# Pipeline fill: the first group's four x loads all issued at the start, and the opening group's q projection moved to its own PSUM bank

A Trainium2 kernel in raw Bass, reviewed for correctness before it was run.

## The reference

~~~python
import numpy as np
import jax
import jax.numpy as jnp
def _softmax(x, axis=-1):
    return jax.nn.softmax(x, axis=axis)
def _gelu(x):
    return jax.nn.gelu(x, approximate=True)
def _silu(x):
    return jax.nn.silu(x)
def _sigmoid(x):
    return jax.nn.sigmoid(x)
def _layernorm(x, axis=-1, eps=1e-05):
    m = jnp.mean(x, axis=axis, keepdims=True)
    v = jnp.var(x, axis=axis, keepdims=True)
    return (x - m) / jnp.sqrt(v + eps)
def _scatter_add(tgt, idx, src, axis=0):
    return tgt.at[idx].add(src)
def _segment_sum(src, seg, n):
    return jax.ops.segment_sum(src, seg, n)
kernel_name = 'mk_adj_preln_d1_adj_r2_506873'
def setup_inputs(seed: int=0):
    np.random.seed(seed)
    _w = jnp.asarray
    def _rec_inputs():
        import jax
        import jax.numpy as jnp
        _gk = jax.random.key(seed)
        x = -0.000125 + 0.9999 * jax.random.normal(jax.random.fold_in(_gk, 1), (64, 128, 512), jnp.float32)
        _w = (1.0 + jnp.arange(128, dtype=jnp.float32)) ** (-0.5)
        _w = _w / _w.mean()
        _pij = jnp.clip(0.03125 * _w[:, None] * _w[None, :], 0.0, 1.0)
        _a = jax.random.uniform(jax.random.fold_in(_gk, 2), (128, 128)) < _pij
        adj = _a.astype(jnp.int32)
        return (x, adj)
    x, adj = _rec_inputs()
    def _L0_gnn_setup():
        import jax, jax.numpy as jnp
        import numpy as np
        B, N, E, H = (64, 256, 512, 16)
        DH = E // H
        key = jax.random.key(seed)
        ks = jax.random.split(key, 5)
        x = jax.random.normal(ks[0], (B, N, E), dtype=jnp.float32)
        Wqkv = jax.random.normal(ks[1], (E, 3 * E), dtype=jnp.float32) * 0.02
        bqkv = jnp.zeros((3 * E,), dtype=jnp.float32)
        Wproj = jax.random.normal(ks[2], (E, E), dtype=jnp.float32) * 0.02
        bproj = jnp.zeros((E,), dtype=jnp.float32)
        adj = jax.random.randint(ks[3], (N, N), 0, 2, dtype=jnp.int32)
        return {'x': x, 'Wqkv': Wqkv, 'bqkv': bqkv, 'Wproj': Wproj, 'bproj': bproj, 'adj': adj}
    _L0_gnn_all = _L0_gnn_setup()
    _L0_gnn_in = {k: v for k, v in _L0_gnn_all.items() if k in ('Wqkv', 'bqkv', 'Wproj', 'bproj')}
    del _L0_gnn_all
    return {'x': x, 'adj': adj, 'L0_gnn_Wqkv': _L0_gnn_in['Wqkv'], 'L0_gnn_bqkv': _L0_gnn_in['bqkv'], 'L0_gnn_Wproj': _L0_gnn_in['Wproj'], 'L0_gnn_bproj': _L0_gnn_in['bproj']}
def reference(x, adj, L0_gnn_Wqkv, L0_gnn_bqkv, L0_gnn_Wproj, L0_gnn_bproj):
    import jax
    import jax.numpy as jnp
    def _L0_gnn_ref(x, Wqkv, bqkv, Wproj, bproj, adj):
        import jax, jax.numpy as jnp
        import numpy as np
        B, N, E, H = (64, 256, 512, 16)
        DH = E // H
        b, n, e = x.shape
        h, dh = (H, e // H)
        qkv = (x @ Wqkv + bqkv).reshape(b, n, 3, h, dh)
        qkv = jnp.transpose(qkv, (2, 0, 3, 1, 4))
        q, k, v = (qkv[0], qkv[1], qkv[2])
        mask = adj + jnp.eye(n, dtype=adj.dtype) > 0
        scale = 1.0 / jnp.sqrt(jnp.asarray(dh, dtype=x.dtype))
        scores = jnp.einsum('bhnd,bhmd->bhnm', q, k) * scale
        scores = jnp.where(mask[None, None], scores, jnp.finfo(scores.dtype).min)
        attn = jax.nn.softmax(scores, axis=-1)
        y = jnp.einsum('bhnm,bhmd->bhnd', attn, v)
        y = jnp.transpose(y, (0, 2, 1, 3)).reshape(b, n, e)
        return y @ Wproj + bproj
    h = jnp.maximum(_layernorm(x, axis=-1), 0.0)
    x = x + _L0_gnn_ref(h, L0_gnn_Wqkv, L0_gnn_bqkv, L0_gnn_Wproj, L0_gnn_bproj, adj)
    return x
_drawn_inputs = setup_inputs
def setup_inputs(seed=0):
    import zlib
    import numpy as np
    out = dict(_drawn_inputs(seed))
    spreads = {'L0_gnn_bqkv': (0.0, 0.1), 'L0_gnn_bproj': (0.0, 0.1)}
    factors = {}
    for name, (base, spread) in spreads.items():
        noise = np.random.default_rng([zlib.crc32(name.encode()), seed]).standard_normal(out[name].shape)
        drawn = base * np.exp(spread * noise) if base else spread * noise
        out[name] = jnp.asarray(drawn.astype(out[name].dtype))
    for name, factor in factors.items():
        out[name] = (out[name] * factor).astype(out[name].dtype)
    return out
~~~

## The kernel before

This version passed the check below.

~~~python
from contextlib import ExitStack
import concourse.bass as bass
from concourse import mybir
F32 = mybir.dt.float32
F32R = mybir.dt.float32r
I32 = mybir.dt.int32
ALU = mybir.AluOpType
ACT = mybir.ActivationFunctionType
AX_X = mybir.AxisListType.X
P = 128
HEADS = 16
EPS = 1e-5
MASKED = -(2.0 ** 126)
GROUP = 4
QUADRANT = 32
UNROLL = 2
def wait(engine, semaphore, value):
    if isinstance(value, int) and value <= 0:
        return
    engine.wait_ge(semaphore, value)
def graph_attention_block(nc, x, adj, w_qkv, b_qk_columns, b_v, w_proj, b_proj, out):
    BATCHES, N, E = x.shape
    GROUPS = BATCHES // GROUP
    CHUNKS = E // P
    HPC = HEADS // CHUNKS
    DH = E // HEADS
    SCALE = float(DH) ** -0.5
    assert N == P and DH == QUADRANT and CHUNKS == GROUP and GROUPS % UNROLL == 0
    with ExitStack() as ctx:
        def sb(name, shape, dt=F32):
            return ctx.enter_context(nc.sbuf_tensor(name, shape, dt))
        def bank(name):
            return ctx.enter_context(nc.psum_tensor(name, [P, 512], F32))
        def sem(name):
            return ctx.enter_context(nc.semaphore(name))
        wqkv_hi = sb("wqkv_hi", [P, CHUNKS, 3 * E], F32R)
        wqkv_lo = sb("wqkv_lo", [P, CHUNKS, 3 * E], F32R)
        wproj_hi = sb("wproj_hi", [P, CHUNKS, E], F32R)
        wproj_lo = sb("wproj_lo", [P, CHUNKS, E], F32R)
        bqk = sb("bqk", [P, 2 * CHUNKS])
        bv_rows = sb("bv_rows", [P, E])
        bproj_rows = sb("bproj_rows", [P, E])
        identity = sb("identity", [P, P])
        mask_bias = sb("mask_bias", [P, P])
        minus_half = sb("minus_half", [P, 1])
        x_in = sb("x_in", [P, 2, E])
        stats = sb("stats", [P, 6])
        mean_var = sb("mean_var", [P, 2, 2])
        var_eps = sb("var_eps", [P, 2, 1])
        rstd = sb("rstd", [P, 2, 1])
        normed = sb("normed", [P, E])
        ht_hi = sb("ht_hi", [P, 2, CHUNKS, GROUP * N], F32R)
        ht_lo = sb("ht_lo", [P, 2, CHUNKS, GROUP * N], F32R)
        qt_hi = sb("qt_hi", [P, 2, CHUNKS, GROUP * N], F32R)
        qt_lo = sb("qt_lo", [P, 2, CHUNKS, GROUP * N], F32R)
        kt = sb("kt", [P, 2, CHUNKS, GROUP * N])
        v = sb("v", [P, 2 * GROUP, E])
        kdiag_hi = sb("kdiag_hi", [P, CHUNKS, HPC * N], F32R)
        kdiag_lo = sb("kdiag_lo", [P, CHUNKS, HPC * N], F32R)
        probs = sb("probs", [P, CHUNKS, HPC * N])
        row_max = sb("row_max", [P, HEADS])
        neg_max = sb("neg_max", [P, HEADS])
        row_sum = sb("row_sum", [P, HEADS])
        inv_sum = sb("inv_sum", [P, HEADS])
        pt = sb("pt", [P, 2, HPC * N])
        yt_hi = sb("yt_hi", [P, CHUNKS, N], F32R)
        yt_lo = sb("yt_lo", [P, CHUNKS, N], F32R)
        residual = sb("residual", [P, 2, E])
        ps_scores = [bank("ps_scores0"), bank("ps_scores1")]
        ps_pt = [bank("ps_pt0"), bank("ps_pt1")]
        ps_qk = bank("ps_qk")
        ps_vo = bank("ps_vo")
        ps_ht = bank("ps_ht")
        ps_yt = bank("ps_yt")
        x_loaded = [sem("x_loaded0"), sem("x_loaded1")]
        res_loaded = [sem("res_loaded0"), sem("res_loaded1")]
        stored = [sem("stored0"), sem("stored1")]
        consts_loaded = sem("consts_loaded")
        w_loaded = [sem("w_k_loaded"), sem("w_q_loaded"), sem("w_v_loaded"), sem("w_proj_loaded")]
        zeroed = sem("zeroed")
        identity_ready = sem("identity_ready")
        mask_step = sem("mask_step")
        w_hi_ready = sem("w_hi_ready")
        w_ready = sem("w_ready")
        stats_ready = sem("stats_ready")
        moments_ready = sem("moments_ready")
        eps_added = sem("eps_added")
        rstd_ready = sem("rstd_ready")
        normed_ready = sem("normed_ready")
        ht_in_psum = sem("ht_in_psum")
        ht_hi_ready = sem("ht_hi_ready")
        ht_ready = sem("ht_ready")
        k_in_psum = sem("k_in_psum")
        kt_ready = sem("kt_ready")
        q_in_psum = sem("q_in_psum")
        q_hi_ready = sem("q_hi_ready")
        q_ready = sem("q_ready")
        v_in_psum = sem("v_in_psum")
        v_ready = sem("v_ready")
        kdiag_hi_ready = sem("kdiag_hi_ready")
        kdiag_ready = sem("kdiag_ready")
        scores_in_psum = sem("scores_in_psum")
        scores_masked = sem("scores_masked")
        max_ready = sem("max_ready")
        neg_max_ready = sem("neg_max_ready")
        exp_ready = sem("exp_ready")
        inv_sum_ready = sem("inv_sum_ready")
        probs_ready = sem("probs_ready")
        pt_in_psum = sem("pt_in_psum")
        pt_ready = sem("pt_ready")
        pv_done = sem("pv_done")
        yt_hi_ready = sem("yt_hi_ready")
        yt_ready = sem("yt_ready")
        proj_in_psum = sem("proj_in_psum")
        res_biased = sem("res_biased")
        out_ready = sem("out_ready")
        def part(w, n):
            return w[:, :, n * E:(n + 1) * E]
        weights = [
            (v[:, 0:GROUP, :], part(wqkv_hi, 1), part(wqkv_lo, 1)),
            (v[:, GROUP:2 * GROUP, :], part(wqkv_hi, 0), part(wqkv_lo, 0)),
            (kt[:, 1, :, :], part(wqkv_hi, 2), part(wqkv_lo, 2)),
            (probs[:, :, :], wproj_hi[:, :, :], wproj_lo[:, :, :]),
        ]
        W_K, W_Q, W_V, W_PROJ = range(4)
        adj_int = pt[:, 0, 0:P].bitcast(I32)
        def by_head(tile):
            return tile.rearrange("p (h n) -> p h n", h=HPC)
        def pipeline(engine, step):
            first, last = 3, GROUPS - 1
            turns = (last - first + 1) // UNROLL
            for i in range(first):
                for t in range(GROUP):
                    step(i, t, i % 2, i < GROUPS, 1 <= i, 2 <= i, i == 2 and t == 0)
            with engine.Fori(first, first + turns * UNROLL, UNROLL) as base:
                for u in range(UNROLL):
                    for t in range(GROUP):
                        step(base + u, t, (first + u) % 2, True, True, True, False)
            for i in range(first + turns * UNROLL, GROUPS + 2):
                for t in range(GROUP):
                    step(i, t, i % 2, i < GROUPS, i <= GROUPS, True, False)
        def has_next(i, t):
            return not isinstance(i, int) or 0 <= 4 * (i - 2) + t + 1 < BATCHES
        block = ctx.enter_context(nc.Block())
        @block.sync
        def _(sp):
            def load_x(f, slot):
                wait(sp, normed_ready, f - 1)
                sp.dma_start(x_in[:, slot, :], x[bass.ds(f, 1)].rearrange("b n e -> (b n) e")).then_inc(x_loaded[slot], 16)
            def store(b, slot):
                sp.wait_ge(out_ready, b + 1)
                sp.dma_start(out[bass.ds(b, 1)].rearrange("b n e -> (b n) e"), residual[:, slot, :]).then_inc(stored[slot], 16)
            def load_weights(n):
                source = w_proj if n == W_PROJ else w_qkv[:, (E, 0, 2 * E)[n]:(2 * E, E, 3 * E)[n]]
                sp.dma_start(weights[n][0], source.rearrange("(k p) n -> p k n", p=P)).then_inc(w_loaded[n], 16)
            load_x(0, 0)
            load_x(1, 1)
            load_weights(W_K)
            load_weights(W_Q)
            sp.dma_start(adj_int, adj).then_inc(consts_loaded, 16)
            sp.dma_start(bqk[:, :], b_qk_columns).then_inc(consts_loaded, 16)
            sp.dma_start(bv_rows[:, :], b_v.to_broadcast([P, E])).then_inc(consts_loaded, 16)
            sp.dma_start(bproj_rows[:, :], b_proj.to_broadcast([P, E])).then_inc(consts_loaded, 16)
            load_weights(W_V)
            load_weights(W_PROJ)
            def step(i, t, par, front, middle, attention, opening):
                slot = t % 2
                if front and not (isinstance(i, int) and i == 0 and t < 2):
                    load_x(4 * i + t, slot)
                if attention:
                    a = 4 * (i - 2) + t
                    earlier = isinstance(i, int) and i == 2 and t < 2
                    if not earlier:
                        store(a - 2, slot)
                        sp.wait_ge(stored[slot], 16 * (2 * (i - 2) + t // 2))
                    sp.dma_start(residual[:, slot, :], x[bass.ds(a, 1)].rearrange("b n e -> (b n) e")).then_inc(res_loaded[slot], 16)
            pipeline(sp, step)
            for b in (BATCHES - 2, BATCHES - 1):
                store(b, b % 2)
            for slot in range(2):
                sp.wait_ge(stored[slot], 16 * (BATCHES // 2))
        @block.gpsimd
        def _(pool):
            nc.gpsimd.memset(identity[:, :], 0.0).then_inc(zeroed, 1)
            nc.gpsimd.memset(minus_half[:, :], -0.5).then_inc(zeroed, 1)
            pool.wait_ge(zeroed, 2)
            nc.gpsimd.affine_select(out=identity[:, :], in_=identity[:, :], compare_op=ALU.not_equal, fill=1.0, base=0,
                                    pattern=[[-1, P]], channel_multiplier=1).then_inc(identity_ready, 1)
            nc.gpsimd.memset(kdiag_hi[:, :, :].bitcast(F32), 0.0).then_inc(zeroed, 1)
            nc.gpsimd.memset(kdiag_lo[:, :, :].bitcast(F32), 0.0).then_inc(zeroed, 1)
            def inverse_std(f, slot):
                pool.wait_ge(eps_added, f + 1)
                nc.gpsimd.tensor_tensor(rstd[:, slot, :], var_eps[:, slot, :], minus_half[:, :], ALU.pow).then_inc(rstd_ready, 1)
            def normalise_probs(a, c):
                pool.wait_ge(inv_sum_ready, 4 * a + c + 1)
                heads = slice(HPC * c, HPC * (c + 1))
                nc.gpsimd.tensor_tensor(by_head(probs[:, c, :]), by_head(probs[:, c, :]),
                                        inv_sum[:, heads].unsqueeze(2).to_broadcast([P, HPC, N]),
                                        ALU.mult).then_inc(probs_ready, 1)
            def step(i, t, par, front, middle, attention, opening):
                a = 4 * (i - 2) + t
                if attention:
                    slot = t % 2
                    pool.wait_ge(res_loaded[slot], 16 * (2 * (i - 2) + t // 2 + 1))
                    pool.wait_ge(consts_loaded, 64)
                    nc.gpsimd.tensor_tensor(residual[:, slot, :], residual[:, slot, :], bproj_rows[:, :],
                                            ALU.add).then_inc(res_biased, 1)
                    normalise_probs(a, 0)
                if front:
                    inverse_std(4 * i + t, t % 2)
                if attention:
                    normalise_probs(a, 1)
                    normalise_probs(a, 2)
                    normalise_probs(a, 3)
            pipeline(pool, step)
        @block.scalar
        def _(act):
            def split_high(n):
                act.wait_ge(w_loaded[n], 16)
                stage, high, _ = weights[n]
                nc.scalar.activation(high, stage, ACT.Copy).then_inc(w_hi_ready, 1)
            def exp_chunk(a, c):
                act.wait_ge(neg_max_ready, 4 * a + c + 1)
                for h in range(HPC * c, HPC * (c + 1)):
                    tile = probs[:, c, N * (h % HPC):N * (h % HPC + 1)]
                    last = nc.scalar.activation(tile, tile, ACT.Exp, bias=neg_max[:, h:h + 1], accum_out=row_sum[:, h:h + 1])
                last.then_inc(exp_ready, 1)
            def pt_chunk(a, c):
                act.wait_ge(pt_in_psum, 4 * a + c + 1)
                wait(act, pv_done, 4 * a + c - 1)
                nc.scalar.activation(pt[:, c % 2, :], ps_pt[c % 2][:, :], ACT.Copy).then_inc(pt_ready, 1)
            def step(i, t, par, front, middle, attention, opening):
                f, m, a = 4 * i + t, 4 * (i - 1) + t, 4 * (i - 2) + t
                if attention:
                    exp_chunk(a, 0)
                if middle:
                    if isinstance(i, int) and i == 1 and t == 0:
                        act.wait_ge(consts_loaded, 64)
                    act.wait_ge(k_in_psum, m + 1)
                    wait(act, kdiag_ready, 16 * (i - 2))
                    nc.scalar.activation(kt[:, 1 - par, t, :], ps_qk[:, :], ACT.Identity,
                                         bias=bqk[:, CHUNKS + t:CHUNKS + t + 1]).then_inc(kt_ready, 1)
                if attention:
                    exp_chunk(a, 1)
                    exp_chunk(a, 2)
                    exp_chunk(a, 3)
                    pt_chunk(a, 0)
                if middle:
                    act.wait_ge(q_in_psum, m + 1)
                    wait(act, scores_in_psum, 16 * (i - 2))
                    nc.scalar.activation(qt_hi[:, 1 - par, t, :], ps_qk[:, :], ACT.Identity,
                                         bias=bqk[:, t:t + 1]).then_inc(q_hi_ready, 1)
                if attention:
                    pt_chunk(a, 1)
                    pt_chunk(a, 2)
                    pt_chunk(a, 3)
                if front:
                    act.wait_ge(ht_in_psum, f + 1)
                    wait(act, v_in_psum, 4 * (i - 1))
                    nc.scalar.activation(ht_hi[:, par, :, N * t:N * (t + 1)], ps_ht[:, :].rearrange("p (k n) -> p k n", k=CHUNKS),
                                         ACT.Relu).then_inc(ht_hi_ready, 1)
                if attention:
                    act.wait_ge(pv_done, 4 * (a + 1))
                    wait(act, proj_in_psum, a)
                    nc.scalar.activation(yt_hi[:, :, :], ps_yt[:, :].rearrange("p (c n) -> p c n", c=CHUNKS),
                                         ACT.Copy).then_inc(yt_hi_ready, 1)
                if isinstance(i, int) and (i, t) in ((0, 0), (0, 1), (0, 3), (1, 0)):
                    split_high({(0, 0): W_K, (0, 1): W_Q, (0, 3): W_V, (1, 0): W_PROJ}[i, t])
            pipeline(act, step)
        @block.vector
        def _(dve):
            def row_stats(slot, loads):
                dve.wait_ge(x_loaded[slot], 16 * loads)
                nc.vector.bn_stats(stats[:, :], x_in[:, slot, :]).then_inc(stats_ready, 1)
            def moments(f, slot):
                nc.vector.bn_aggr(mean_var[:, slot, :], stats[:, :]).then_inc(moments_ready, 1)
                dve.wait_ge(moments_ready, f + 1)
                nc.vector.tensor_scalar(var_eps[:, slot, :], mean_var[:, slot, 1:2], EPS, None, ALU.add).then_inc(eps_added, 1)
            def normalise(f, slot):
                dve.wait_ge(rstd_ready, f + 1)
                wait(dve, ht_in_psum, f)
                nc.vector.tensor_scalar(normed[:, :], x_in[:, slot, :], mean_var[:, slot, 0:1], rstd[:, slot, :],
                                        ALU.subtract, ALU.mult).then_inc(normed_ready, 1)
            def split_low(n):
                dve.wait_ge(w_hi_ready, n + 1)
                stage, high, low = weights[n]
                nc.vector.tensor_tensor(low, stage, high.bitcast(F32), ALU.subtract).then_inc(w_ready, 1)
            def keep_v(m, i, t, par):
                dve.wait_ge(v_in_psum, m + 1)
                wait(dve, pv_done, 16 * (i - 2))
                nc.vector.tensor_tensor(v[:, GROUP * (1 - par) + t, :], ps_vo[:, :], bv_rows[:, :], ALU.add).then_inc(v_ready, 1)
            def low_ht(f, t, par):
                dve.wait_ge(ht_hi_ready, f + 1)
                nc.vector.scalar_tensor_tensor(out=ht_lo[:, par, :, N * t:N * (t + 1)],
                                               in0=ps_ht[:, :].rearrange("p (k n) -> p k n", k=CHUNKS), scalar=0.0,
                                               in1=ht_hi[:, par, :, N * t:N * (t + 1)].bitcast(F32),
                                               op0=ALU.max, op1=ALU.subtract).then_inc(ht_ready, 1)
            def make_mask():
                dve.wait_ge(consts_loaded, 64)
                dve.wait_ge(identity_ready, 1)
                nc.vector.tensor_tensor(mask_bias[:, :], adj_int, identity[:, :], ALU.add).then_inc(mask_step, 1)
                dve.wait_ge(mask_step, 1)
                nc.vector.tensor_scalar(mask_bias[:, :], mask_bias[:, :], 0.0, None, ALU.is_gt).then_inc(mask_step, 1)
                dve.wait_ge(mask_step, 2)
                nc.vector.tensor_scalar(mask_bias[:, :], mask_bias[:, :], 1.0, -MASKED, ALU.subtract, ALU.mult).then_inc(mask_step, 1)
                dve.wait_ge(mask_step, 3)
            def masked_max(a, c):
                dve.wait_ge(scores_in_psum, 4 * a + c + 1)
                wait(dve, pt_in_psum, 4 * a + c - 3)
                nc.vector.scalar_tensor_tensor(out=by_head(probs[:, c, :]), in0=by_head(ps_scores[c % 2][:, :]), scalar=SCALE,
                                               in1=mask_bias[:, :].unsqueeze(1).to_broadcast([P, HPC, N]),
                                               op0=ALU.mult, op1=ALU.add).then_inc(scores_masked, 1)
                heads = slice(HPC * c, HPC * (c + 1))
                dve.wait_ge(scores_masked, 4 * a + c + 1)
                nc.vector.tensor_reduce(row_max[:, heads], by_head(probs[:, c, :]), AX_X, ALU.max).then_inc(max_ready, 1)
                dve.wait_ge(max_ready, 4 * a + c + 1)
                nc.vector.tensor_scalar(neg_max[:, heads], row_max[:, heads], -1.0, None, ALU.mult).then_inc(neg_max_ready, 1)
            def invert_sum(a, c):
                heads = slice(HPC * c, HPC * (c + 1))
                dve.wait_ge(exp_ready, 4 * a + c + 1)
                nc.vector.reciprocal(inv_sum[:, heads], row_sum[:, heads]).then_inc(inv_sum_ready, 1)
            def step(i, t, par, front, middle, attention, opening):
                f, m, a = 4 * i + t, 4 * (i - 1) + t, 4 * (i - 2) + t
                if isinstance(i, int) and (i, t) == (1, 0):
                    split_low(W_V)
                if isinstance(i, int) and (i, t) == (1, 1):
                    split_low(W_PROJ)
                    make_mask()
                if attention:
                    masked_max(a, 0)
                if front:
                    row_stats(t % 2, 2 * i + t // 2 + 1)
                if attention:
                    masked_max(a, 1)
                if front:
                    dve.wait_ge(stats_ready, f + 1)
                if attention:
                    invert_sum(a, 0)
                if front:
                    moments(f, t % 2)
                    if not middle and t > 0:
                        low_ht(f - 1, t - 1, par)
                        if t == 2:
                            split_low(W_K)
                if attention:
                    masked_max(a, 2)
                    invert_sum(a, 1)
                    masked_max(a, 3)
                    invert_sum(a, 2)
                if has_next(i, t):
                    nxt, npar, nt = (a + 1, par if t < 3 else 1 - par, (t + 1) % GROUP)
                    dve.wait_ge(kt_ready, group_steps(i, t))
                    if attention:
                        dve.wait_ge(scores_in_psum, 4 * (a + 1))
                    dve.wait_ge(zeroed, 4)
                    for j in range(HPC):
                        rows = slice(QUADRANT * j, QUADRANT * (j + 1))
                        nc.vector.tensor_copy(kdiag_hi[rows, :, N * j:N * (j + 1)],
                                              kt[rows, npar, :, N * nt:N * (nt + 1)]).then_inc(kdiag_hi_ready, 1)
                if attention and not opening:
                    add_residual(a - 1, (t - 1) % 2)
                if attention:
                    invert_sum(a, 3)
                if has_next(i, t):
                    for j in range(HPC):
                        rows = slice(QUADRANT * j, QUADRANT * (j + 1))
                        dve.wait_ge(kdiag_hi_ready, 4 * nxt + j + 1)
                        nc.vector.tensor_tensor(kdiag_lo[rows, :, N * j:N * (j + 1)], kt[rows, npar, :, N * nt:N * (nt + 1)],
                                                kdiag_hi[rows, :, N * j:N * (j + 1)].bitcast(F32),
                                                ALU.subtract).then_inc(kdiag_ready, 1)
                if front:
                    normalise(f, t % 2)
                if middle and not attention:
                    keep_v(m, i, t, par)
                if middle:
                    dve.wait_ge(q_hi_ready, m + 1)
                    nc.vector.scalar_tensor_tensor(out=qt_lo[:, 1 - par, t, :], in0=ps_qk[:, :], scalar=bqk[:, t:t + 1],
                                                   in1=qt_hi[:, 1 - par, t, :].bitcast(F32),
                                                   op0=ALU.add, op1=ALU.subtract).then_inc(q_ready, 1)
                if middle and attention:
                    keep_v(m, i, t, par)
                if front and middle:
                    low_ht(f, t, par)
                if front and not middle and t == GROUP - 1:
                    low_ht(f, t, par)
                    split_low(W_Q)
                if attention:
                    dve.wait_ge(yt_hi_ready, a + 1)
                    nc.vector.tensor_tensor(yt_lo[:, :, :], ps_yt[:, :].rearrange("p (c n) -> p c n", c=CHUNKS),
                                            yt_hi[:, :, :].bitcast(F32), ALU.subtract).then_inc(yt_ready, 1)
            def group_steps(i, t):
                return 4 * (i - 1) if t < GROUP - 1 else 4 * i
            def add_residual(b, slot):
                dve.wait_ge(proj_in_psum, b + 1)
                dve.wait_ge(res_biased, b + 1)
                nc.vector.tensor_tensor(residual[:, slot, :], ps_vo[:, :], residual[:, slot, :], ALU.add).then_inc(out_ready, 1)
            pipeline(dve, step)
            add_residual(BATCHES - 1, (BATCHES - 1) % 2)
        @block.tensor
        def _(pe):
            pe.wait_ge(identity_ready, 1)
            def three_passes(out_tile, stationary, moving, ks, first, last):
                (s_hi, s_lo), (m_hi, m_lo) = stationary, moving
                for k in ks:
                    for n, (s, m) in enumerate(((s_hi, m_hi), (s_hi, m_lo), (s_lo, m_hi))):
                        done = nc.tensor.matmul(out_tile, s(k), m(k), start=(first and k == ks[0] and n == 0),
                                                stop=(last and k == ks[-1] and n == 2))
                return done
            def projection(out_tile, stationary, moving, half):
                ks = list(range(CHUNKS // 2)) if half == 0 else list(range(CHUNKS // 2, CHUNKS))
                return three_passes(out_tile, stationary, moving, ks, half == 0, half == 1)
            def parts(hi, lo, at):
                return (lambda k: at(hi, k)), (lambda k: at(lo, k))
            def qk_half(i, t, par, offset, half):
                return projection(ps_qk[:, :],
                                  parts(wqkv_hi, wqkv_lo, lambda w, k: w[:, k, offset + P * t:offset + P * (t + 1)]),
                                  parts(ht_hi, ht_lo, lambda h, k: h[:, 1 - par, k, :]), half)
            def k_half(i, t, par, half):
                m = 4 * (i - 1) + t
                if half == 0:
                    if t == 0:
                        pe.wait_ge(w_ready, W_K + 1)
                        pe.wait_ge(ht_ready, 4 * i)
                    wait(pe, q_ready, m)
                done = qk_half(i, t, par, E, half)
                if half == 1:
                    done.then_inc(k_in_psum, 1)
            def q_half(i, t, par, half):
                m = 4 * (i - 1) + t
                if half == 0:
                    if t == 0:
                        pe.wait_ge(w_ready, W_Q + 1)
                    pe.wait_ge(kt_ready, m + 1)
                done = qk_half(i, t, par, 0, half)
                if half == 1:
                    done.then_inc(q_in_psum, 1)
            def v_half(i, t, par, half, after_projection):
                if half == 0 and t == 0:
                    pe.wait_ge(w_ready, W_V + 1)
                if half == 0 and after_projection:
                    pe.wait_ge(out_ready, 4 * (i - 2) + t)
                elif half == 0:
                    wait(pe, v_ready, 4 * (i - 1) + t)
                done = projection(ps_vo[:, :],
                                  parts(ht_hi, ht_lo, lambda h, k: h[:, 1 - par, k, N * t:N * (t + 1)]),
                                  parts(wqkv_hi, wqkv_lo, lambda w, k: w[:, k, 2 * E:3 * E]), half)
                if half == 1:
                    done.then_inc(v_in_psum, 1)
            def proj_half(b, vs, half):
                if half == 0:
                    pe.wait_ge(w_ready, W_PROJ + 1)
                    pe.wait_ge(yt_ready, b + 1)
                    pe.wait_ge(v_ready, vs)
                done = projection(ps_vo[:, :], parts(yt_hi, yt_lo, lambda y, k: y[:, k, :]),
                                  parts(wproj_hi, wproj_lo, lambda w, k: w[:, k, :]), half)
                if half == 1:
                    done.then_inc(proj_in_psum, 1)
            def scores(i, t, par, c):
                a = 4 * (i - 2) + t
                if c == 0:
                    pe.wait_ge(kdiag_ready, 4 * (a + 1))
                    if t == 0:
                        pe.wait_ge(q_ready, 4 * (i - 1))
                wait(pe, scores_masked, 4 * a + c - 1)
                three_passes(ps_scores[c % 2][:, :],
                             parts(qt_hi, qt_lo, lambda q, _: q[:, par, c, N * t:N * (t + 1)]),
                             parts(kdiag_hi, kdiag_lo, lambda k, _: k[:, c, :]), [0], True, True).then_inc(scores_in_psum, 1)
            def transpose_probs(a, c):
                pe.wait_ge(probs_ready, 4 * a + c + 1)
                wait(pe, pt_ready, 4 * a + c - 1)
                for j in range(HPC):
                    last = nc.tensor.transpose(ps_pt[c % 2][:, N * j:N * (j + 1)], probs[:, c, N * j:N * (j + 1)], identity[:, :])
                last.then_inc(pt_in_psum, 1)
            def pv(i, t, par, c):
                a = 4 * (i - 2) + t
                if c == 0:
                    pe.wait_ge(v_ready, a + 1)
                    wait(pe, yt_ready, a)
                pe.wait_ge(pt_ready, 4 * a + c + 1)
                for j in range(HPC):
                    h = HPC * c + j
                    last = nc.tensor.matmul(ps_yt[QUADRANT * j:QUADRANT * (j + 1), N * c:N * (c + 1)],
                                            v[:, GROUP * par + t, DH * h:DH * (h + 1)],
                                            pt[:, c % 2, N * j:N * (j + 1)], start=True, stop=True)
                last.then_inc(pv_done, 1)
            def transpose_rows(f):
                pe.wait_ge(normed_ready, f + 1)
                wait(pe, ht_ready, f)
                for k in range(CHUNKS):
                    last = nc.tensor.transpose(ps_ht[:, N * k:N * (k + 1)], normed[:, P * k:P * (k + 1)], identity[:, :])
                last.then_inc(ht_in_psum, 1)
            def step(i, t, par, front, middle, attention, opening):
                f, a = 4 * i + t, 4 * (i - 2) + t
                v_steps = 4 * (i - 1) + t
                if not middle or (isinstance(i, int) and i > GROUPS):
                    v_steps = BATCHES
                if attention:
                    scores(i, t, par, 0)
                if middle:
                    k_half(i, t, par, 0)
                if attention:
                    scores(i, t, par, 1)
                if middle:
                    k_half(i, t, par, 1)
                if attention:
                    scores(i, t, par, 2)
                    if not opening:
                        proj_half(a - 1, v_steps, 0)
                    scores(i, t, par, 3)
                    if not opening:
                        proj_half(a - 1, v_steps, 1)
                if middle and not attention:
                    v_half(i, t, par, 0, False)
                    v_half(i, t, par, 1, False)
                if middle:
                    q_half(i, t, par, 0)
                if attention:
                    transpose_probs(a, 0)
                if middle:
                    q_half(i, t, par, 1)
                if attention:
                    transpose_probs(a, 1)
                if middle and attention:
                    v_half(i, t, par, 0, not opening)
                if attention:
                    transpose_probs(a, 2)
                    pv(i, t, par, 0)
                if middle and attention:
                    v_half(i, t, par, 1, not opening)
                if attention:
                    transpose_probs(a, 3)
                    pv(i, t, par, 1)
                if front:
                    transpose_rows(f)
                if attention:
                    pv(i, t, par, 2)
                    pv(i, t, par, 3)
            pipeline(pe, step)
            proj_half(BATCHES - 1, BATCHES, 0)
            proj_half(BATCHES - 1, BATCHES, 1)
def kernel(x, adj, L0_gnn_Wqkv, L0_gnn_bqkv, L0_gnn_Wproj, L0_gnn_bproj):
    import numpy as np
    import concourse.bacc as bacc
    from concourse.bass_utils import run_bass_kernel_spmd
    e = L0_gnn_Wproj.shape[0]
    bqkv = np.asarray(L0_gnn_bqkv)
    arrays = {
        "x": np.ascontiguousarray(x),
        "adj": np.ascontiguousarray(adj),
        "w_qkv": np.ascontiguousarray(L0_gnn_Wqkv),
        "b_qk_columns": np.ascontiguousarray(bqkv[:2 * e].reshape(2 * e // P, P).T),
        "b_v": np.ascontiguousarray(bqkv[2 * e:].reshape(1, e)),
        "w_proj": np.ascontiguousarray(L0_gnn_Wproj),
        "b_proj": np.ascontiguousarray(np.asarray(L0_gnn_bproj).reshape(1, e)),
    }
    nc = bacc.Bacc("TRN2", target_bir_lowering=False, num_devices=1)
    args = [nc.dram_tensor(f"in_{name}", a.shape, mybir.dt.from_np(a.dtype), kind="ExternalInput").ap()
            for name, a in arrays.items()]
    out = nc.dram_tensor("out_0", arrays["x"].shape, F32, kind="ExternalOutput").ap()
    graph_attention_block(nc, *args, out)
    r = run_bass_kernel_spmd(nc, [{f"in_{name}": a for name, a in arrays.items()}], core_ids=[0])
    return r.results[0]["out_0"]
~~~

## The change

The change shortens the start of the pipeline. All four x tiles of the first group are requested at once, tiles 2 and 3 being staged in the two `residual` slots, which are idle until attention begins, so that no load waits for an earlier normalisation. In the group that runs projections without attention, q is accumulated in the idle `ps_scores[0]` while k keeps `ps_qk`, so that k and q no longer wait for each other's evacuation. From the third group on, the banks and x tiles are used as before.

~~~diff
--- before.py
+++ after.py
@@ -71,8 +71,10 @@
         ps_qk = bank("ps_qk")
         ps_vo = bank("ps_vo")
         ps_ht = bank("ps_ht")
         ps_yt = bank("ps_yt")
+        def q_bank(attention):
+            return ps_qk if attention else ps_scores[0]
         x_loaded = [sem("x_loaded0"), sem("x_loaded1")]
         res_loaded = [sem("res_loaded0"), sem("res_loaded1")]
         stored = [sem("stored0"), sem("stored1")]
         consts_loaded = sem("consts_loaded")
@@ -123,8 +125,11 @@
             (probs[:, :, :], wproj_hi[:, :, :], wproj_lo[:, :, :]),
         ]
         W_K, W_Q, W_V, W_PROJ = range(4)
         adj_int = pt[:, 0, 0:P].bitcast(I32)
+        def x_tile(i, t):
+            early = isinstance(i, int) and i == 0 and t >= 2
+            return (residual if early else x_in)[:, t % 2, :]
         def by_head(tile):
             return tile.rearrange("p (h n) -> p h n", h=HPC)
         def pipeline(engine, step):
             first, last = 3, GROUPS - 1
@@ -143,19 +148,20 @@
             return not isinstance(i, int) or 0 <= 4 * (i - 2) + t + 1 < BATCHES
         block = ctx.enter_context(nc.Block())
         @block.sync
         def _(sp):
-            def load_x(f, slot):
-                wait(sp, normed_ready, f - 1)
-                sp.dma_start(x_in[:, slot, :], x[bass.ds(f, 1)].rearrange("b n e -> (b n) e")).then_inc(x_loaded[slot], 16)
+            def load_x(i, t):
+                f, slot = 4 * i + t, t % 2
+                wait(sp, normed_ready, f - 1 if not (isinstance(i, int) and i == 0) else 0)
+                sp.dma_start(x_tile(i, t), x[bass.ds(f, 1)].rearrange("b n e -> (b n) e")).then_inc(x_loaded[slot], 16)
             def store(b, slot):
                 sp.wait_ge(out_ready, b + 1)
                 sp.dma_start(out[bass.ds(b, 1)].rearrange("b n e -> (b n) e"), residual[:, slot, :]).then_inc(stored[slot], 16)
             def load_weights(n):
                 source = w_proj if n == W_PROJ else w_qkv[:, (E, 0, 2 * E)[n]:(2 * E, E, 3 * E)[n]]
                 sp.dma_start(weights[n][0], source.rearrange("(k p) n -> p k n", p=P)).then_inc(w_loaded[n], 16)
-            load_x(0, 0)
-            load_x(1, 1)
+            for t in range(GROUP):
+                load_x(0, t)
             load_weights(W_K)
             load_weights(W_Q)
             sp.dma_start(adj_int, adj).then_inc(consts_loaded, 16)
             sp.dma_start(bqk[:, :], b_qk_columns).then_inc(consts_loaded, 16)
@@ -164,10 +170,10 @@
             load_weights(W_V)
             load_weights(W_PROJ)
             def step(i, t, par, front, middle, attention, opening):
                 slot = t % 2
-                if front and not (isinstance(i, int) and i == 0 and t < 2):
-                    load_x(4 * i + t, slot)
+                if front and not (isinstance(i, int) and i == 0):
+                    load_x(i, t)
                 if attention:
                     a = 4 * (i - 2) + t
                     earlier = isinstance(i, int) and i == 2 and t < 2
                     if not earlier:
@@ -247,9 +253,9 @@
                     pt_chunk(a, 0)
                 if middle:
                     act.wait_ge(q_in_psum, m + 1)
                     wait(act, scores_in_psum, 16 * (i - 2))
-                    nc.scalar.activation(qt_hi[:, 1 - par, t, :], ps_qk[:, :], ACT.Identity,
+                    nc.scalar.activation(qt_hi[:, 1 - par, t, :], q_bank(attention)[:, :], ACT.Identity,
                                          bias=bqk[:, t:t + 1]).then_inc(q_hi_ready, 1)
                 if attention:
                     pt_chunk(a, 1)
                     pt_chunk(a, 2)
@@ -268,19 +274,20 @@
                     split_high({(0, 0): W_K, (0, 1): W_Q, (0, 3): W_V, (1, 0): W_PROJ}[i, t])
             pipeline(act, step)
         @block.vector
         def _(dve):
-            def row_stats(slot, loads):
-                dve.wait_ge(x_loaded[slot], 16 * loads)
-                nc.vector.bn_stats(stats[:, :], x_in[:, slot, :]).then_inc(stats_ready, 1)
+            def row_stats(i, t):
+                dve.wait_ge(x_loaded[t % 2], 16 * (2 * i + t // 2 + 1))
+                nc.vector.bn_stats(stats[:, :], x_tile(i, t)).then_inc(stats_ready, 1)
             def moments(f, slot):
                 nc.vector.bn_aggr(mean_var[:, slot, :], stats[:, :]).then_inc(moments_ready, 1)
                 dve.wait_ge(moments_ready, f + 1)
                 nc.vector.tensor_scalar(var_eps[:, slot, :], mean_var[:, slot, 1:2], EPS, None, ALU.add).then_inc(eps_added, 1)
-            def normalise(f, slot):
+            def normalise(i, t):
+                f, slot = 4 * i + t, t % 2
                 dve.wait_ge(rstd_ready, f + 1)
                 wait(dve, ht_in_psum, f)
-                nc.vector.tensor_scalar(normed[:, :], x_in[:, slot, :], mean_var[:, slot, 0:1], rstd[:, slot, :],
+                nc.vector.tensor_scalar(normed[:, :], x_tile(i, t), mean_var[:, slot, 0:1], rstd[:, slot, :],
                                         ALU.subtract, ALU.mult).then_inc(normed_ready, 1)
             def split_low(n):
                 dve.wait_ge(w_hi_ready, n + 1)
                 stage, high, low = weights[n]
@@ -328,9 +335,9 @@
                     make_mask()
                 if attention:
                     masked_max(a, 0)
                 if front:
-                    row_stats(t % 2, 2 * i + t // 2 + 1)
+                    row_stats(i, t)
                 if attention:
                     masked_max(a, 1)
                 if front:
                     dve.wait_ge(stats_ready, f + 1)
@@ -368,14 +375,14 @@
                         nc.vector.tensor_tensor(kdiag_lo[rows, :, N * j:N * (j + 1)], kt[rows, npar, :, N * nt:N * (nt + 1)],
                                                 kdiag_hi[rows, :, N * j:N * (j + 1)].bitcast(F32),
                                                 ALU.subtract).then_inc(kdiag_ready, 1)
                 if front:
-                    normalise(f, t % 2)
+                    normalise(i, t)
                 if middle and not attention:
                     keep_v(m, i, t, par)
                 if middle:
                     dve.wait_ge(q_hi_ready, m + 1)
-                    nc.vector.scalar_tensor_tensor(out=qt_lo[:, 1 - par, t, :], in0=ps_qk[:, :], scalar=bqk[:, t:t + 1],
+                    nc.vector.scalar_tensor_tensor(out=qt_lo[:, 1 - par, t, :], in0=q_bank(attention)[:, :], scalar=bqk[:, t:t + 1],
                                                    in1=qt_hi[:, 1 - par, t, :].bitcast(F32),
                                                    op0=ALU.add, op1=ALU.subtract).then_inc(q_ready, 1)
                 if middle and attention:
                     keep_v(m, i, t, par)
@@ -410,29 +417,35 @@
                 ks = list(range(CHUNKS // 2)) if half == 0 else list(range(CHUNKS // 2, CHUNKS))
                 return three_passes(out_tile, stationary, moving, ks, half == 0, half == 1)
             def parts(hi, lo, at):
                 return (lambda k: at(hi, k)), (lambda k: at(lo, k))
-            def qk_half(i, t, par, offset, half):
-                return projection(ps_qk[:, :],
+            def qk_half(bank, i, t, par, offset, half):
+                return projection(bank[:, :],
                                   parts(wqkv_hi, wqkv_lo, lambda w, k: w[:, k, offset + P * t:offset + P * (t + 1)]),
                                   parts(ht_hi, ht_lo, lambda h, k: h[:, 1 - par, k, :]), half)
-            def k_half(i, t, par, half):
+            def k_half(i, t, par, half, attention, opening):
                 m = 4 * (i - 1) + t
                 if half == 0:
                     if t == 0:
                         pe.wait_ge(w_ready, W_K + 1)
                         pe.wait_ge(ht_ready, 4 * i)
-                    wait(pe, q_ready, m)
-                done = qk_half(i, t, par, E, half)
+                    if attention and not opening:
+                        pe.wait_ge(q_ready, m)
+                    else:
+                        wait(pe, kt_ready, m)
+                done = qk_half(ps_qk, i, t, par, E, half)
                 if half == 1:
                     done.then_inc(k_in_psum, 1)
-            def q_half(i, t, par, half):
+            def q_half(i, t, par, half, attention):
                 m = 4 * (i - 1) + t
                 if half == 0:
                     if t == 0:
                         pe.wait_ge(w_ready, W_Q + 1)
-                    pe.wait_ge(kt_ready, m + 1)
-                done = qk_half(i, t, par, 0, half)
+                    if attention:
+                        pe.wait_ge(kt_ready, m + 1)
+                    else:
+                        wait(pe, q_ready, m)
+                done = qk_half(q_bank(attention), i, t, par, 0, half)
                 if half == 1:
                     done.then_inc(q_in_psum, 1)
             def v_half(i, t, par, half, after_projection):
                 if half == 0 and t == 0:
@@ -496,13 +509,13 @@
                     v_steps = BATCHES
                 if attention:
                     scores(i, t, par, 0)
                 if middle:
-                    k_half(i, t, par, 0)
+                    k_half(i, t, par, 0, attention, opening)
                 if attention:
                     scores(i, t, par, 1)
                 if middle:
-                    k_half(i, t, par, 1)
+                    k_half(i, t, par, 1, attention, opening)
                 if attention:
                     scores(i, t, par, 2)
                     if not opening:
                         proj_half(a - 1, v_steps, 0)
@@ -512,13 +525,13 @@
                 if middle and not attention:
                     v_half(i, t, par, 0, False)
                     v_half(i, t, par, 1, False)
                 if middle:
-                    q_half(i, t, par, 0)
+                    q_half(i, t, par, 0, attention)
                 if attention:
                     transpose_probs(a, 0)
                 if middle:
-                    q_half(i, t, par, 1)
+                    q_half(i, t, par, 1, attention)
                 if attention:
                     transpose_probs(a, 1)
                 if middle and attention:
                     v_half(i, t, par, 0, not opening)
~~~

## The check

The check is the build for the chip, then a run in the instruction-level simulator with its race detector on. The run must end, and the outputs must be finite and agree with the reference within bounds. The ways it can end:

A. it passes
B. a data race: two accesses to the same memory (SBUF, PSUM or DRAM) that nothing orders, a PSUM bank conflict among them
C. a semaphore race: a wait that different increments can meet, or an increment or clear that is not ordered with a wait and can change what the wait sees
D. deadlock or hang: instructions wait on each other for ever, whether the build finds the cycle, the simulator stops, or the run times out
E. NaN or inf turns up in an output or on the way
F. wrong values: finite, but they differ from the reference by more than the check allows
G. a read of memory that was never written or still holds another tile's data, or an access out of bounds
H. the build refuses the kernel: no space, an operand or instruction that the hardware rules do not allow, or a check of the builder such as low-precision accumulation
I. the chip stops the program with an error

## The review, before the run

**x loads and `x_loaded` (least trust).** The prologue now runs `for t in range(GROUP): load_x(0, t)`. For `i == 0` the wait value is 0, and `wait` returns without emitting anything. Four DMAs are therefore issued back to back:
- f=0 into `x_in[0]` and f=2 into `residual[0]`, each adding 16 to `x_loaded[0]`.
- f=1 into `x_in[1]` and f=3 into `residual[1]`, each adding 16 to `x_loaded[1]`.

DVE's first `row_stats(0, 0)` waits for `x_loaded[0] >= 16`, then reads `x_in[:, 0, :]`. Two increments of 16 are in flight on that semaphore with nothing ordering them. The value 16 can come from f=0, from f=2, or from a mixture of partial counts. A mixture does not make the read of `x_in[0]` safe. `x_loaded[1]` has the same problem with f=1 and f=3.

Sharing the SP queue does not help. The Trainium skill's DMA page says completion is not FIFO per issuing engine, and it asks for one semaphore per in-flight slot.

The old code had no such overlap. Load f=2 waited for `normed_ready >= 1`, which follows the `x_loaded[0] >= 16` wait. Elsewhere the kernel keeps the same discipline: `w_loaded` is four semaphores, and `consts_loaded` is awaited only at its full 64. The later waits are sound, since 32 needs both loads. f=4 is issued after `normed_ready >= 3`, so the wait for 32 is unambiguous.

**`residual` reused as x staging.** Readers are `bn_stats` and `normalise` at f=2 and f=3. The next writer is SP's residual load at i=2. At i=2, t=0, `load_x(2, 0)` precedes it and waits for `normed_ready >= 7`; at t=1 the wait is 8. Both are past 4, so this is safe. Pool and the stores touch `residual` only from i=2.

**`x_in` reuse.** f=4 overwrites f=0's slot after `normed_ready >= 3`, and f=5 overwrites f=1's after 4. Both are safe.

**`ps_scores[0]` as the q bank at i=1.** PE writes it after `wait(pe, q_ready, m)`, so DVE's low-part read of the previous q is done. That read itself waits for `q_hi_ready`, so ACT's read is done too, and the two readers never overlap. The first `scores` at i=2, t=0 waits for `q_ready >= 4`, which covers all four q tiles, before writing the bank. Both writers use `start=True` over the full 512 columns.

**`ps_qk`.** At i=1 only k uses it, and `kt_ready >= m` orders its reuse. At the opening step, `kt_ready >= 4` suffices because no q went there. At i=2, t=0, q waits for `kt_ready >= 5`. At t=1, k returns to `q_ready >= 5`, which covers q number 4. The steady loop and the tail keep the former waits, since `attention` is true and `opening` false.

**Flags on each engine.** ACT and DVE pick the bank by `q_bank(attention)` with the same step flags as PE. All calls of `k_half`, `q_half`, `row_stats` and `normalise` match their new signatures. With a loop expression for `i`, `x_tile` falls back to `x_in`.

**Deadlock.** The new q wait concerns the previous q. DVE's previous step reaches that increment needing from PE only results already issued, so there is no cycle.

**Staging, shapes, numerics.** Weight staging in `v`, `kt[:, 1]` and `probs` keeps its `w_hi_ready` and `w_ready` ordering. Both x buffers are `[P, E]` F32 slices. No arithmetic changes, and if f=0 happens to land first the values are right.

The only open suspicion is the pair of loads sharing each `x_loaded` semaphore below an intermediate wait. A race detector that treats DMA completions as unordered would reject it at DVE's first x wait, even if the simulated timing gives correct data.

Chances: A 0.14, B 0.07, C 0.74, D 0.01, E 0.005, F 0.01, G 0.01, H 0.01, I 0.005.

Forecast: C

## The result

The version failed with a semaphore race.

~~~text
SemaphoreRace: DVE (I-2024) waits for semaphore $100 x_loaded0 >= 16, which can be met by SP (I-52) (incremented it to 16) and also by SP (I-54) (incremented it to 32): on hardware the wait may pass after either.
~~~

## The repair

A later version passed the same check. Against the failing version:

~~~diff
--- before.py
+++ after.py
@@ -75,6 +75,7 @@
         def q_bank(attention):
             return ps_qk if attention else ps_scores[0]
         x_loaded = [sem("x_loaded0"), sem("x_loaded1")]
+        early_x_loaded = [sem("early_x_loaded0"), sem("early_x_loaded1")]
         res_loaded = [sem("res_loaded0"), sem("res_loaded1")]
         stored = [sem("stored0"), sem("stored1")]
         consts_loaded = sem("consts_loaded")
@@ -126,9 +127,11 @@
         ]
         W_K, W_Q, W_V, W_PROJ = range(4)
         adj_int = pt[:, 0, 0:P].bitcast(I32)
-        def x_tile(i, t):
-            early = isinstance(i, int) and i == 0 and t >= 2
-            return (residual if early else x_in)[:, t % 2, :]
+        def x_arrival(i, t):
+            slot = t % 2
+            if isinstance(i, int) and i == 0:
+                return (x_in[:, slot, :], x_loaded[slot], 16) if t < 2 else (residual[:, slot, :], early_x_loaded[slot], 16)
+            return x_in[:, slot, :], x_loaded[slot], 16 * (2 * i + t // 2)
         def by_head(tile):
             return tile.rearrange("p (h n) -> p h n", h=HPC)
         def pipeline(engine, step):
@@ -150,9 +153,10 @@
         @block.sync
         def _(sp):
             def load_x(i, t):
-                f, slot = 4 * i + t, t % 2
+                f = 4 * i + t
+                tile, loaded, _ = x_arrival(i, t)
                 wait(sp, normed_ready, f - 1 if not (isinstance(i, int) and i == 0) else 0)
-                sp.dma_start(x_tile(i, t), x[bass.ds(f, 1)].rearrange("b n e -> (b n) e")).then_inc(x_loaded[slot], 16)
+                sp.dma_start(tile, x[bass.ds(f, 1)].rearrange("b n e -> (b n) e")).then_inc(loaded, 16)
             def store(b, slot):
                 sp.wait_ge(out_ready, b + 1)
                 sp.dma_start(out[bass.ds(b, 1)].rearrange("b n e -> (b n) e"), residual[:, slot, :]).then_inc(stored[slot], 16)
@@ -276,8 +280,9 @@
         @block.vector
         def _(dve):
             def row_stats(i, t):
-                dve.wait_ge(x_loaded[t % 2], 16 * (2 * i + t // 2 + 1))
-                nc.vector.bn_stats(stats[:, :], x_tile(i, t)).then_inc(stats_ready, 1)
+                tile, loaded, count = x_arrival(i, t)
+                dve.wait_ge(loaded, count)
+                nc.vector.bn_stats(stats[:, :], tile).then_inc(stats_ready, 1)
             def moments(f, slot):
                 nc.vector.bn_aggr(mean_var[:, slot, :], stats[:, :]).then_inc(moments_ready, 1)
                 dve.wait_ge(moments_ready, f + 1)
@@ -286,7 +291,7 @@
                 f, slot = 4 * i + t, t % 2
                 dve.wait_ge(rstd_ready, f + 1)
                 wait(dve, ht_in_psum, f)
-                nc.vector.tensor_scalar(normed[:, :], x_tile(i, t), mean_var[:, slot, 0:1], rstd[:, slot, :],
+                nc.vector.tensor_scalar(normed[:, :], x_arrival(i, t)[0], mean_var[:, slot, 0:1], rstd[:, slot, :],
                                         ALU.subtract, ALU.mult).then_inc(normed_ready, 1)
             def split_low(n):
                 dve.wait_ge(w_hi_ready, n + 1)
~~~

## Which parts matter

Each of these was run through the same check:

- only the part of the repair at lines 78 to 78 (from `res_loaded = [sem("res_loaded0"), sem("res_loaded1")]`) of the failing version: failed with a semaphore race, as before

## Why

**The fault.** In the failing version SP begins with `for t in range(GROUP):` / `load_x(0, t)`. For `i == 0` the wait value passed to `wait` is 0, and `wait` returns without emitting anything. All four loads are therefore issued with no wait between them. Each ends in `.then_inc(x_loaded[slot], 16)` with `slot = t % 2`, so f=0 and f=2 both add 16 to `x_loaded[0]`, and f=1 and f=3 both add 16 to `x_loaded[1]`.

DVE's `row_stats` waits with `dve.wait_ge(x_loaded[t % 2], 16 * (2 * i + t // 2 + 1))`. On `x_loaded[0]` that value is 16 only at i=0, t=0, so the wait in the message guards `bn_stats` on f=0 in `x_in[:, 0, :]`. The first two increments of `x_loaded[0]` in SP's code order are f=0 (to 16) and f=2 (to 32). These are the message's I-52 and I-54. Nothing orders I-54's increment after the wait, and nothing orders it after I-52's completion. A value of 16 may therefore come in part from f=2, which fills `residual[:, 0, :]`, while f=0 has not yet filled all of `x_in[:, 0, :]`.

The earlier version reused the same semaphore safely. Its load of f=2 waited for `normed_ready >= 1`, and DVE reaches that increment only after its own wait for 16. In the failing version the wait for 32 is still sound, because it needs both loads in full. From f=4 on, loads again follow `normed_ready`.

**What the repair does.** It adds `early_x_loaded`, one semaphore per early load, and replaces `x_tile` by `x_arrival`, which returns the tile, the semaphore and the count together. `load_x` increments the semaphore returned, and `row_stats` waits on it.
- f=2 and f=3 are now each the only increment of their own semaphore, awaited at 16.
- On `x_loaded[0]` the next increment after f=0 is f=4. It is issued after `normed_ready >= 3`, which lies behind DVE's wait for 16.

This is a cure and not a silencing: each wait now has one possible source.

The count also had to change, from `16 * (2 * i + t // 2 + 1)` to `16 * (2 * i + t // 2)` for i ≥ 1, because f=2 and f=3 no longer count on `x_loaded`. f=4 now brings `x_loaded[0]` to 32. With the old count DVE would wait there for 48. The third increment is f=6, whose load needs `normed_ready >= 5`, and that increment is f=4's `normalise`, which comes after the wait. That would be a deadlock (not run).

**Which parts matter.** The declaration of `early_x_loaded` alone, run by itself, fails as before, as it must while no instruction uses it. The cure lies in using it in `load_x` and `row_stats` through `x_arrival`. No run separates those hunks. The new line in `normalise` only takes the tile from the renamed helper; the tile is the same.

The second bank for q, the changed `kt_ready` and `q_ready` waits and the staging in `residual` are all kept by the repair, and the repaired version passes. None of them is the cause of this failure.

**Not settled.** The message names only `x_loaded0`. By the code `x_loaded1` has the same fault with f=1 and f=3, but no run reports it. No run shows whether the failing version would have computed right values.

## On a chip

Yes, it could do harm: `bn_stats` may read partitions of `x_in[:, 0, :]` that f=0 has not yet filled, because completions of f=2 can help bring the semaphore to 16, and the statistics of that tile would then be wrong. This rests on the Trainium skill's page "DMA: Bandwidth & Descriptors", which reports on trn2 that two in-flight DMAs sharing a semaphore let a wait pass early, with a few partitions read stale. This kernel was not run on a chip.

## The review in hindsight

The review was right in cause, place and letter. The deciding step was to ask, for the wait of 16, which increments could be in flight when it is evaluated: "Two increments of 16 are in flight on that semaphore with nothing ordering them." It reached this by working out that `wait` emits nothing for a value of 0, so the loads of f=2 and f=3 lose the `normed_ready` order that the earlier version gave them.

It then compared the old code, where f=2 followed `normed_ready >= 1`. That showed that the shared semaphore had been safe only because of the wait that the change removed. It also separated the intermediate wait (16) from the sound one (32), and the message confirms the first by naming 16, with increments to 16 and to 32; that 32 is sound follows from the code.

Its clearance of the q bank, of the `residual` staging and of the `ps_qk` waits agrees with the repaired version, which keeps all three and passes. No real flaw is visible in the reasoning.

## What to carry to other kernels

When a change issues DMAs earlier or drops a wait before one, list every semaphore those DMAs increment and check whether two of its increments can now be in flight below a wait for the smaller count. Issue order on one queue does not make the first increment the first DMA's. Unless the later load is ordered after the wait or after the earlier load's completion, give each load in flight its own semaphore, or wait only for the full total of every increment that can have been issued before that wait is met. After moving an increment to another semaphore, recount every later wait on the old one.
